# A change to a kernel

A Trainium2 kernel in raw Bass. Each change is traced through the code before it is run; then its result is given, and at the end why.

## The inputs

From the reference program:

~~~python
kernel_name = 'mk_adj_resnorm_d1_adj_r2_ecdd06'
_drawn_inputs = setup_inputs
def setup_inputs(seed: int=0):
    np.random.seed(seed)
    _w = jnp.asarray
    def _rec_inputs():
        import jax
        import jax.numpy as jnp
        _gk = jax.random.key(seed)
        x = 7.22e-05 + 1 * jax.random.normal(jax.random.fold_in(_gk, 1), (4096, 512), jnp.float32)
        _w = (1.0 + jnp.arange(4096, dtype=jnp.float32)) ** (-0.5)
        _w = _w / _w.mean()
        _pij = jnp.clip(0.000488281 * _w[:, None] * _w[None, :], 0.0, 1.0)
        _a = jax.random.uniform(jax.random.fold_in(_gk, 2), (4096, 4096)) < _pij
        _af = _a.astype(jnp.float32)
        adj = _af
        return (x, adj)
    x, adj = _rec_inputs()
    def _L0_gnn_setup():
        import jax, jax.numpy as jnp
        import numpy as np
        N = 4096
        D = 512
        key = jax.random.key(seed)
        ks = jax.random.split(key, 13)
        w_scale = 1.0 / np.sqrt(D)
        inp = {'query': jax.random.normal(ks[0], (N, D), dtype=jnp.float32), 'key': jax.random.normal(ks[1], (N, D), dtype=jnp.float32), 'value': jax.random.normal(ks[2], (N, D), dtype=jnp.float32), 'adj_matrix': jax.random.randint(ks[3], (N, N), 0, 2).astype(jnp.float32), 'Wq': jax.random.normal(ks[4], (D, D), dtype=jnp.float32) * w_scale, 'bq': jax.random.normal(ks[5], (D,), dtype=jnp.float32) * 0.01, 'Wk': jax.random.normal(ks[6], (D, D), dtype=jnp.float32) * w_scale, 'bk': jax.random.normal(ks[7], (D,), dtype=jnp.float32) * 0.01, 'Wv': jax.random.normal(ks[8], (D, D), dtype=jnp.float32) * w_scale, 'bv': jax.random.normal(ks[9], (D,), dtype=jnp.float32) * 0.01, 'Wm': jax.random.normal(ks[10], (D, D), dtype=jnp.float32) * w_scale, 'bm': jax.random.normal(ks[11], (D,), dtype=jnp.float32) * 0.01}
        return inp
    _L0_gnn_all = _L0_gnn_setup()
    _L0_gnn_in = {k: v for k, v in _L0_gnn_all.items() if k in ('key', 'value', 'Wq', 'bq', 'Wk', 'bk', 'Wv', 'bv', 'Wm', 'bm')}
    del _L0_gnn_all
    return {'x': x, 'adj': adj, 'L0_gnn_key': _L0_gnn_in['key'], 'L0_gnn_value': _L0_gnn_in['value'], 'L0_gnn_Wq': _L0_gnn_in['Wq'], 'L0_gnn_bq': _L0_gnn_in['bq'], 'L0_gnn_Wk': _L0_gnn_in['Wk'], 'L0_gnn_bk': _L0_gnn_in['bk'], 'L0_gnn_Wv': _L0_gnn_in['Wv'], 'L0_gnn_bv': _L0_gnn_in['bv'], 'L0_gnn_Wm': _L0_gnn_in['Wm'], 'L0_gnn_bm': _L0_gnn_in['bm']}
def setup_inputs(seed=0):
    import zlib
    import numpy as np
    out = dict(_drawn_inputs(seed))
    spreads = {}
    factors = {'L0_gnn_bq': 61.364, 'L0_gnn_bk': 64.0, 'L0_gnn_bv': 6.99, 'L0_gnn_bm': 6.509}
    for name, (base, spread) in spreads.items():
        noise = np.random.default_rng([zlib.crc32(name.encode()), seed]).standard_normal(out[name].shape)
        drawn = base * np.exp(spread * noise) if base else spread * noise
        out[name] = jnp.asarray(drawn.astype(out[name].dtype))
    for name, factor in factors.items():
        out[name] = (out[name] * factor).astype(out[name].dtype)
    return out
~~~

## The kernel

This version passes the check below. Parts that the changes do not touch are left out, as marked.

~~~python
from contextlib import ExitStack, contextmanager
import concourse.bass as bass
from concourse import mybir
F32 = mybir.dt.float32
BF16 = mybir.dt.bfloat16
I32 = mybir.dt.int32
ALU = mybir.AluOpType
ACT = mybir.ActivationFunctionType
AX_X = mybir.AxisListType.X
P = 128
N = 4096
D = 512
DC = D // P
T = N // P
G8 = 8
GK = N // G8
K4 = GK // P
CH = 3
SLOTS = CH * P
GS = SLOTS // G8
SPC = P // G8
MAXR = -(-GK // GS)
NB = N // 512
BT = 8
LB = T // BT
CELLS = BT * G8
PASSES = GS // 8
KV = 4
XB = 4
YB = 8
VS = 3
QB = 2
EARLY = 4
AB = 4
INV_SCALE = 1.0 / float(N) ** 0.5
MASKED = -1e9
TINY = 1e-5
C_ID = 0
C_DESC = C_ID + P
C_GRP = C_DESC + GK
C_SEL = C_GRP + P
C_BK = C_SEL + BT
C_BA = C_BK + 1
C_THR = C_BA + T
C_NEG = C_THR + MAXR - 1
C_EPS = C_NEG + 1
C_B = C_EPS + 1
C_TWO = C_B + 3 * DC
C_BV = C_TWO + 1
C_GRP2 = C_BV + 1
C_ALL = C_GRP2 + P
S_BETA = SLOTS - 2
S_REST = SLOTS - 1
def build(nc, adj_tiles, adj_cols, key, valueT, x, xT, wq, wk, wv, wmT, bm, consts, table, out):
    with ExitStack() as ctx:
        def sb(name, shape, dt=F32):
            return ctx.enter_context(nc.sbuf_tensor(name, shape, dt))
        def sem(name):
            return ctx.enter_context(nc.semaphore(name))
        bank = [ctx.enter_context(nc.psum_tensor(f"bank{i}", [P, 512], F32)) for i in range(8)]
# ... lines 61 to 69 left out
        M = sb("M", [P, DC, D])
# ... lines 71 to 91 left out
        O = big[:, :].rearrange("p (t d) -> p t d", t=T)
# ... lines 93 to 106 left out
        keyT_flat = keyT[:, :, :].rearrange("p a k -> p (a k)")
        at_beta, at_rest = (keyT_flat[:, i * 512:(i + 1) * 512].rearrange("p (e k) -> p e k", e=DC) for i in range(2))
        v_spare = keyT_flat[:, 1024:1536]
        bm_row = score[0:1, 0:D]
# ... lines 111 to 115 left out
        G = y_buf[:, 0:DC, :]
        v_part = sb("v_part", [P, NB, DC])
        v_col = sb("v_col", [P, DC])
        chunk_max = sb("chunk_max", [P, 2])
        new_max = sb("new_max", [P, 2])
# ... lines 121 to 162 left out
        abs_sb = sem("abs_sb")
        vsum_part = sem("vsum_part")
        v_col_sb = sem("v_col_sb")
        wide_sum_sb = sem("wide_sum_sb")
        v_ps = sem("v_ps")
        v_sb = sem("v_sb")
# ... lines 169 to 172 left out
        list_ps = sem("list_ps")
        left_sb = sem("left_sb")
        counted = sem("counted")
        took = sem("took")
        spread_sb = sem("spread_sb")
        spread_ps = sem("spread_ps")
        index_ready = sem("index_ready")
        half_ready = sem("half_ready")
        lead_sb = sem("lead_sb")
# ... lines 182 to 184 left out
        q_sb = sem("q_sb")
# ... lines 186 to 188 left out
        adjT_ps = sem("adjT_ps")
        adjT_sb = sem("adjT_sb")
        score_ps = sem("score_ps")
        prod_sb = sem("prod_sb")
# ... lines 193 to 253 left out
        FIRST = 18
        LIST_AT = {2: 6, 3: 14}
        COUNTS = 22
        UNITS = NB * DC
        AHEAD = DC + 1
        V_SLOT = (0, 1, 2, 0, 1, 2, 0, 1)
        V_USES = [V_SLOT.count(i) for i in range(VS)]
        def one_tile(ap, t):
            return ap[bass.ds(t, 1)].rearrange("a p d -> p (a d)")
        def wait_apart(eng, s, value):
            eng.wait_ge(s, value)
            eng.sem_inc(passed, 1)
        def trees_of(i):
            return [FIRST + i] if FIRST + i < T else []
        def list_step(i):
            for b, at in LIST_AT.items():
                if at <= i <= at + PASSES:
                    return b, i - at
            return None, None
        def sqrt_of(i):
            last = {T - 1: [T - 4, T - 3], T: [T - 2, T - 1]}
            return last[i] if i in last else list(range(i - 5, i - 1)) if i % 4 == 1 and 5 <= i < T - 1 else []
        def finish_of(i):
            return sqrt_of(i) if i >= T - 1 else sqrt_of(i - 1)
        def q_unit(i):
            return AHEAD + i if AHEAD + i < UNITS else None
        @contextmanager
        def overflow(eng):
            eng.wait_ge(rounds_ready, 1)
            n = eng.value_load(rounds_i[0:1, 0:1], min_val=0, max_val=MAXR)
            with eng.If(n > 0):
                eng.wait_ge(again, 1)
                yield n
        block = ctx.enter_context(nc.Block())
        @block.sync
        def _(sp):
            def load_xT(nb):
                sp.wait_ge(q_ps, DC * (nb - 1))
                sp.dma_start(col_buf[nb % 2], xT[nb]).then_inc(cols_in[nb % 2], 16)
            def load_x(t):
                if t >= XB:
                    sp.wait_ge(y_sb, t - XB + 1)
                sp.dma_start(x_buf[:, t % XB, :], x_tiles[t]).then_inc(x_in[t % XB], 16)
            def store(t):
                sp.wait_ge(fin_sb, t + 1)
                sp.dma_start(out_tiles[t], y_buf[:, t % YB, :]).then_inc(stored[t % YB], 16)
# ... lines 300 to 305 left out
            for t in range(XB):
                load_x(t)
            sp.wait_ge(v_ps, UNITS - DC)
            for nb in range(NB):
                sp.dma_start(table[nb * 512:(nb + 1) * 512, 0:D], key[nb * 512:(nb + 1) * 512, :]).then_inc(table_in, 16)
# ... lines 311 to 334 left out
        def _(pool):
            def gather(t):
                b = t % KV
                if t % BT == 0:
                    pool.wait_ge(index_ready, (t // BT + 1) * (2 * CH))
                if t >= KV:
                    pool.wait_ge(pv_ps, t - KV + 1)
# ... lines 342 to 347 left out
                if t >= KV:
                    gather_adj(t)
            def load_adj(t):
                if t >= AB:
                    pool.wait_ge(adj_used, t - AB + 1)
                pool.dma_start(adj_buf[t % AB], adj_tiles[t]).then_inc(adj_in[t % AB], 16)
            def gather_keys(t):
                for c in range(CH):
                    pool.indirect_dma_start(
                        kv[:, t, c, 0:D], None, key,
                        bass.IndirectOffsetOnAxis(index[:, t, c:c + 1], 0),
                        bounds_check=N - 1, oob_is_err=False,
                    ).then_inc(gathered[t], 16)
            def gather_values(t):
                for c in range(CH):
                    pool.indirect_dma_start(
                        kv[:, t, c, D:2 * D], None, table.rearrange("n (h d) -> (n h) d", h=2),
                        bass.IndirectOffsetOnAxis(half_index[:, t, c:c + 1], 0),
                        bounds_check=2 * N - 1, oob_is_err=False,
                    ).then_inc(v_gathered[t], 16)
            def gather_adj(t):
                b = t % KV
                if t >= KV:
                    pool.wait_ge(adjT_ps, t - KV + 1)
                for c in range(CH):
                    pool.indirect_dma_start(
                        adj_g[:, b, c, :], None, adj_cols,
                        bass.IndirectOffsetOnAxis(index[:, t, CH + c:CH + c + 1], 0),
                    ).then_inc(adj_gathered[b], 16)
            nc.gpsimd.memset(kv_flat[:, 0:kv_half], 0.0).then_inc(kv_zeroed, 1)
            pool.wait_ge(prep_ps, 1)
            for t in range(2):
                load_adj(t)
            for t, units in ((2, 1), (3, 2), (4, 4), (5, 6), (6, 8), (7, 10), (8, 12)):
                pool.wait_ge(v_ps, units)
                load_adj(t)
            pool.wait_ge(prep_ps, DC + 2)
            load_adj(9)
            pool.wait_ge(prep_ps, 2 * DC + 2)
            load_adj(10)
            pool.wait_ge(prep_ps, 2 * DC + 3)
            nc.gpsimd.memset(kv_flat[:, kv_half:2 * kv_half], 0.0).then_inc(kv_zeroed, 1)
            for t, units in ((11, 14), (12, 16), (13, 18), (14, 20)):
                pool.wait_ge(v_ps, units)
                load_adj(t)
            pool.wait_ge(kv_zeroed, 2)
            pool.wait_ge(index_ready, 2 * CH)
            for t in range(EARLY):
                gather_keys(t)
                gather_adj(t)
                if t + 15 < FIRST:
                    load_adj(t + 15)
            pool.wait_ge(spare_sb, KV)
            for i in range(VS):
                pool.wait_ge(v_stored[i], 16 * V_USES[i])
            pool.wait_ge(half_ready, CH)
            for t in range(EARLY):
                gather_values(t)
            for i in range(2):
                for t in trees_of(i):
                    load_adj(t)
            pool.wait_ge(table_in, 16 * NB)
            for i in range(1, T - KV + 1):
                for t in trees_of(i + 1):
                    load_adj(t)
                gather(i + KV - 1)
            with overflow(pool) as n:
                pool.wait_ge(g_zeroed, 1)
                with pool.Fori(0, n) as r:
                    with pool.Fori(0, NB) as nb:
                        block_no = r * NB + nb
                        for j in range(4):
                            it = block_no * 4 + j
                            if j == 0:
                                wait_apart(pool, g_index, r * (2 * CH * LB) + 2 * CH * LB)
                            wait_apart(pool, g_pv_ps, it + 1)
                            nc.gpsimd.tensor_copy(index_now[:, :],
                                                  index[:, bass.ds(nb * 4 + j, 1), :].rearrange("p a c -> p (a c)")
                                                  ).then_inc(g_copied, 1)
                            wait_apart(pool, g_copied, it + 1)
                            for c in range(CH):
                                pool.indirect_dma_start(
                                    adj_g[:, 0, c, :], None, adj_cols,
                                    bass.IndirectOffsetOnAxis(index_now[:, CH + c:CH + c + 1], 0),
                                ).then_inc(g_adj_in, 16)
                            for c in range(CH):
# ... lines 434 to 439 left out
        def _(pe):
            bias = [cst[:, C_B + i * DC:C_B + (i + 1) * DC] for i in range(3)]
            def value_rows(t):
                nb, k = t // DC, t % DC
                if t == 0:
                    pe.wait_ge(prep_sb, DC)
                if k == 0:
                    pe.wait_ge(cols_in[nb % 2], 16 * (nb // 2 + 1))
                if t >= 2:
                    pe.wait_ge(v_sb, t - 1)
                for d in range(DC):
                    mm = nc.tensor.matmul(bank[4 + t % 2][:, :], col_buf[nb % 2][:, d, k * P:(k + 1) * P], G[:, d, :],
                                          start=(d == 0), stop=(d == DC - 1))
                mm.then_inc(v_ps, 1)
            def project(u, ps, first=0, last=DC - 1):
                nb, a = u // DC, u % DC
                if a == 0 and first == 0:
                    pe.wait_ge(cols_in[nb % 2], 16 * ((NB + nb) // 2 + 1))
                for d in range(first, last + 1):
                    mm = nc.tensor.matmul(ps[:, :], M[:, d, a * P:(a + 1) * P], col_buf[nb % 2][:, d, :],
                                          start=(d == 0), stop=(d == DC - 1))
                if last == DC - 1:
                    mm.then_inc(q_ps, 1)
            def lists(b):
                pe.wait_ge(any_sb, (b + 1) * BT)
                for k in range(K4):
                    mm = nc.tensor.matmul(bank[7][0:CELLS, k * P:(k + 1) * P],
                                          any_[:, k, b * BT:(b + 1) * BT, :].rearrange("p t g -> p (t g)"),
                                          ident16[:, :], start=True, stop=True)
                mm.then_inc(list_ps, 1)
            def spread_slots(b):
                if b >= 1:
                    pe.wait_ge(index_ready, b * (2 * CH))
                if b == 1:
                    pe.wait_ge(half_ready, CH)
                for c in range(CH):
                    pe.wait_ge(spread_sb, b * CH + c + 1)
                    mm = nc.tensor.matmul(bank[2][:, c * BT:(c + 1) * BT], spread[:, c, :], tile_select,
                                          start=True, stop=True)
                mm.then_inc(spread_ps, 1)
# ... lines 480 to 487 left out
            pe.wait_ge(bm_in, 16)
            for e in range(DC):
                nc.tensor.matmul(bank[6][:, :], at_beta[:, e, :], m_right[:, e, :], start=(e == 0), stop=False)
            nc.tensor.matmul(bank[6][:, :], sel_beta[:, :], bm_row, start=False, stop=False)
            for t in range(3 * DC):
                value_rows(t)
            pe.wait_ge(weights_in, 32)
            for a in range(DC):
                for e in range(DC):
                    mm = nc.tensor.matmul(bank[a][:, :], w_left[:, e, a * P:(a + 1) * P], w_right[:, e, :],
                                          start=(e == 0), stop=(e == DC - 1))
                mm.then_inc(prep_ps, 1)
            pe.wait_ge(bias_dot, 1)
            nc.tensor.matmul(bank[7][:, 0:DC], ones[:, :], small[:, 0:DC], start=True, stop=True).then_inc(prep_ps, 1)
            pe.wait_ge(wide_bias_sb, 2 * DC)
            pe.wait_ge(prep_sb, DC + 2)
            for n, (w, wide) in enumerate(((w_left, wide_k), (w_right, wide_q))):
                for e in range(DC):
                    mm = nc.tensor.matmul(bank[n][:, :], wide[:, e, :], w[:, e, :], start=(e == 0), stop=(e == DC - 1))
                mm.then_inc(prep_ps, 1)
            for t in range(3 * DC, UNITS):
                value_rows(t)
                if t == 14:
                    pe.wait_ge(prep_sb, 2 * DC + 1)
                    lists(0)
                if t == 19:
                    pe.wait_ge(prep_sb, 2 * DC)
                    spread_slots(0)
                if t == 28:
                    lists(1)
            pe.wait_ge(wide_sum_sb, DC)
            for d in range(DC):
                mm = nc.tensor.matmul(bank[6][:, :], at_rest[:, d, :], G[:, d, :], start=False, stop=(d == DC - 1))
            mm.then_inc(spare_ps, 1)
            spread_slots(1)
            pe.wait_ge(v_sb, UNITS)
            pe.wait_ge(u_sb, DC)
            for u in range(AHEAD):
                if u >= 2:
                    pe.wait_ge(q_sb, u - 1)
                project(u, bank[4 + u % 2])
            pe.wait_ge(q_sb, AHEAD)
            pe.wait_ge(spare_sb, KV)
            def keys(t):
                pe.wait_ge(gathered[t % KV], (t // KV + 1) * (16 * CH))
                if t >= 1:
                    pe.wait_ge(keyT_sb, t * CH)
                for c in range(CH):
                    for a in range(DC):
                        mm = nc.tensor.transpose(key_bank[c][:, a * P:(a + 1) * P], kv[:, t % KV, c, a * P:(a + 1) * P],
                                                 ident)
                    mm.then_inc(keyT_ps, 1)
            def adj_transposes(t):
                pe.wait_ge(adj_gathered[t % KV], (t // KV + 1) * (16 * CH))
                if t >= 1:
                    pe.wait_ge(adjT_sb, t)
                if t == 0:
                    pe.wait_ge(index_ready, 2 * (2 * CH))
                elif t >= 2 and list_step(t - 2)[1] == PASSES:
                    pe.wait_ge(index_ready, (list_step(t - 2)[0] + 1) * (2 * CH))
                elif t == COUNTS + 2:
                    pe.wait_ge(lead_sb, 2)
                for c in range(CH):
                    mm = nc.tensor.transpose(bank[2][:, c * P:(c + 1) * P], adj_g[:, t % KV, c, :], ident)
                mm.then_inc(adjT_ps, 1)
            def scores(t):
                pe.wait_ge(keyT_sb, (t + 1) * CH)
                pe.wait_ge(q_sb, (t // 4 + 1) * DC)
                if t >= 1:
                    pe.wait_ge(prod_sb, t)
                for a in range(DC):
                    mm = nc.tensor.matmul(bank[3][:, 0:SLOTS], qT[:, t // 4 % QB, a, t % 4 * P:(t % 4 + 1) * P],
                                          keyT[:, a, :], start=(a == 0), stop=(a == DC - 1))
                mm.then_inc(score_ps, 1)
            def prob_transposes(t):
                pe.wait_ge(weight_sb, t + 1)
                pe.wait_ge(denom_sb, t + 1)
                if t >= 1:
                    pe.wait_ge(probT_sb, t)
                for c in range(CH):
                    mm = nc.tensor.transpose(bank[4][:, c * P:(c + 1) * P], score[:, c * P:(c + 1) * P], ident)
                mm.then_inc(probT_ps, 1)
            def values(t):
                pe.wait_ge(probT_sb, t + 1)
                if t < EARLY:
                    pe.wait_ge(v_gathered[t], 16 * CH)
                if t >= 1:
                    pe.wait_ge(y_sb, t)
                for c in range(CH):
                    mm = nc.tensor.matmul(bank[5][:, :], probT[:, c * P:(c + 1) * P], kv[:, t % KV, c, D:2 * D],
                                          start=(c == 0), stop=(c == CH - 1))
                mm.then_inc(pv_ps, 1)
            keys(0)
            adj_transposes(0)
            for i in range(T + 1):
                b, step = list_step(i)
                if i < T:
                    scores(i)
                if step == 0:
                    pe.wait_ge(q_sb, q_unit(i - 1) + 1)
                    lists(b)
                if i >= 1:
                    values(i - 1)
                if i + 1 < T:
                    keys(i + 1)
                    adj_transposes(i + 1)
                u = q_unit(i)
                if u is not None:
                    pe.wait_ge(q_sb, u)
                    if step == 0:
                        pe.wait_ge(left_sb, b + 1)
                    project(u, bank[7], 0, 1)
                if i < T:
                    prob_transposes(i)
                if u is not None:
                    project(u, bank[7], 2, 3)
                if step == PASSES:
                    pe.wait_ge(adjT_sb, i + 2)
                    spread_slots(b)
                if i == COUNTS:
                    pe.wait_ge(adjT_sb, i + 2)
                    pe.wait_ge(lead_sb, 1)
                    nc.tensor.matmul(bank[2][0:1, 384:512], small[:, 44:45], ident, start=True, stop=True
                                     ).then_inc(lead_ps, 1)
            with overflow(pe) as n:
                pe.sem_inc(g_pv_ps, 1)
                with pe.Fori(0, n) as r:
                    for b in range(LB):
                        for c in range(CH):
                            wait_apart(pe, g_spread_sb, r * (LB * CH) + (b * CH + c + 1))
                            nc.tensor.matmul(bank[6][:, (b * CH + c) * BT:(b * CH + c + 1) * BT], g_spread[:, c, :],
                                             tile_select, start=True, stop=True).then_inc(g_spread_ps, 1)
                    wait_apart(pe, g_index, r * (2 * CH * LB) + 2 * CH * LB)
                    with pe.Fori(0, NB) as nb:
                        block_no = r * NB + nb
                        wait_apart(pe, g_xT_in, block_no * 16 + 16)
                        for a in range(DC):
                            wait_apart(pe, g_q_sb, block_no * DC + (a + 1))
                            for d in range(DC):
                                mm = nc.tensor.matmul(bank[7][:, :], M[:, d, a * P:(a + 1) * P], g_xT[:, d, :],
                                                      start=(d == 0), stop=(d == DC - 1))
                            mm.then_inc(g_q_ps, 1)
                        wait_apart(pe, g_q_sb, block_no * DC + (DC + 1))
                        for j in range(4):
                            it = block_no * 4 + j
                            wait_apart(pe, g_kv_in, it * (16 * CH) + 16 * CH)
                            for c in range(CH):
                                for a in range(DC):
                                    mm = nc.tensor.transpose(key_bank[c][:, a * P:(a + 1) * P],
                                                             kv[:, 0, c, a * P:(a + 1) * P], ident)
                                mm.then_inc(g_keyT_ps, 1)
                            wait_apart(pe, g_adj_in, it * (16 * CH) + 16 * CH)
                            for c in range(CH):
                                mm = nc.tensor.transpose(bank[2][:, c * P:(c + 1) * P], adj_g[:, 0, c, :], ident)
# ... lines 642 to 663 left out
        def _(act):
            def load_cols(j):
                act.dma_start(col_buf[j % 2], valueT[j] if j < NB else xT[j - NB]).then_inc(cols_in[j % 2], 16)
            def copy_value(t):
                nb, k = t // DC, t % DC
                act.wait_ge(v_ps, t + 1)
                slot = V_SLOT[nb]
                uses = V_SLOT[:nb].count(slot)
                if k == 0 and uses:
                    act.wait_ge(v_stored[slot], 16 * uses)
                nc.scalar.activation(v_out[slot][:, k, :], bank[4 + t % 2][:, :], ACT.Copy).then_inc(v_sb, 1)
                if k == DC - 1:
                    act.wait_ge(vsum_part, t + 1)
                    load_cols(nb + 2)
                    act.wait_ge(v_sb, t + 1)
                    act.dma_start(table_blocks[nb][:, :, D:2 * D], v_out[slot]).then_inc(v_stored[slot], 16)
            def add_values(nb, d):
                act.wait_ge(cols_in[nb % 2], 16 * (nb // 2 + 1))
                if nb + d:
                    act.wait_ge(vsum_part, nb * DC + d)
                nc.scalar.activation(v_spare, col_buf[nb % 2][:, d, :], ACT.Copy,
                                     accum_out=v_part[:, nb, d:d + 1]).then_inc(vsum_part, 1)
            for e in range(DC):
                act.dma_start(m_right[:, e, :], wmT[e * P:(e + 1) * P, :]).then_inc(weights2_in[e], 16)
            load_cols(0)
            load_cols(1)
            for a in range(DC):
                act.wait_ge(prep_ps, a + 1)
                nc.scalar.activation(G[:, a, :], bank[a][:, :], ACT.Copy).then_inc(prep_sb, 1)
            for t in range(UNITS):
                add_values(t // DC, t % DC)
                copy_value(t)
# ... lines 696 to 708 left out
            def copy_q(u, ps):
                nb, a = u // DC, u % DC
                act.wait_ge(q_ps, u + 1)
                if u == 0:
                    act.wait_ge(u_sb, DC)
                if u in (0, DC):
                    act.wait_ge(v_stored[2 if u == 0 else 0], 16 * V_USES[2 if u == 0 else 0])
                if nb >= QB:
                    act.wait_ge(score_ps, (nb - QB + 1) * 4)
                nc.scalar.activation(qT[:, nb % QB, a, :], ps[:, :], ACT.Identity, bias=u_col[:, a:a + 1]
                                     ).then_inc(q_sb, 1)
            for u in range(AHEAD):
                copy_q(u, bank[4 + u % 2])
            def copy_keys(t):
                if t >= 1:
                    act.wait_ge(score_ps, t)
                for c in range(CH):
                    act.wait_ge(keyT_ps, t * CH + c + 1)
                    nc.scalar.activation(keyT[:, :, c * P:(c + 1) * P],
                                         key_bank[c][:, :].rearrange("p (a k) -> p a k", a=DC), ACT.Copy
                                         ).then_inc(keyT_sb, 1)
            def copy_adj(t):
                act.wait_ge(adjT_ps, t + 1)
                if t >= 1:
                    act.wait_ge(prod_sb, t)
                nc.scalar.activation(adjT[:, :], bank[2][:, 0:SLOTS], ACT.Copy).then_inc(adjT_sb, 1)
            def sizes(t):
                act.wait_ge(prod_sb, t + 1)
                nc.scalar.activation(size[:, :], score[:, 0:SLOTS], ACT.Abs).then_inc(abs_sb, 1)
            def exps(t):
                p = t % 2
                act.wait_ge(new_max_sb, t + 1)
                if t >= 2:
                    act.wait_ge(denom_sb, t - 1)
                nc.scalar.activation(score[:, 0:SLOTS], score[:, 0:SLOTS], ACT.Exp, bias=new_max[:, p:p + 1],
                                     accum_out=p_sum[:, p:p + 1]).then_inc(exp_sb, 1)
            def copy_prob(t):
                act.wait_ge(probT_ps, t + 1)
                if t >= 1:
                    act.wait_ge(pv_ps, t)
                nc.scalar.activation(probT[:, :], bank[4][:, 0:SLOTS], ACT.Copy).then_inc(probT_sb, 1)
            def roots(ts):
                act.wait_ge(mean_sb, ts[-1] + 1)
                nc.scalar.activation(std[:, ts[0]:ts[-1] + 1], mean_var[:, ts[0]:ts[-1] + 1, 1], ACT.Sqrt,
                                     bias=cst[:, C_EPS:C_EPS + 1]).then_inc(std_sb, 1)
            def finish(t, i):
                act.wait_ge(shift_sb, sum(1 for k in range(i if i < T - 1 else i + 1) if sqrt_of(k)))
                nc.scalar.activation(y_buf[:, t % YB, :], y_buf[:, t % YB, :], ACT.Identity, bias=shift[:, t:t + 1],
                                     scale=rstd[:, t:t + 1]).then_inc(fin_sb, 1)
# ... lines 758 to 811 left out
        def _(dve):
# ... lines 813 to 815 left out
            dve.wait_ge(filled, 2)
            nc.vector.memset(at_rest, 0.0).then_inc(filled, 1)
            nc.vector.memset(at_beta, 0.0).then_inc(filled, 1)
            nc.vector.memset(sel_beta[:, :], 0.0).then_inc(filled, 1)
# ... lines 820 to 827 left out
            def reduce_tile(t):
                dve.wait_ge(adj_in[t % AB], 16 * (t // AB + 1))
                if t >= 1:
                    dve.wait_ge(tree, 3 * t)
                nc.vector.tensor_tensor(t1, adj_buf[t % AB][:, 0:2048], adj_buf[t % AB][:, 2048:4096], ALU.logical_or
                                        ).then_inc(adj_used, 1)
                dve.wait_ge(adj_used, t + 1)
                nc.vector.tensor_tensor(t2, t1[:, 0:1024], t1[:, 1024:2048], ALU.max).then_inc(tree, 1)
                dve.wait_ge(tree, 3 * t + 1)
                nc.vector.tensor_tensor(t3, t2[:, 0:512], t2[:, 512:1024], ALU.max).then_inc(tree, 1)
                dve.wait_ge(tree, 3 * t + 2)
                if t >= 1:
                    dve.wait_ge(any_sb, t)
                nc.vector.tensor_tensor(t4, t3[:, 0:256], t3[:, 256:512], ALU.max).then_inc(tree, 1)
                dve.wait_ge(tree, 3 * t + 3)
                nc.vector.tensor_reduce(any_[:, :, t, :], t4.rearrange("p (r k g) -> p k g r", r=8, k=K4), AX_X, ALU.max
                                        ).then_inc(any_sb, 1)
            def number(b):
                dve.wait_ge(list_ps, b + 1)
                nc.vector.scalar_tensor_tensor(left[:, b, :], bank[7][0:CELLS, :], 0.0, descending, ALU.is_gt, ALU.mult
                                               ).then_inc(left_sb, 1)
            def count(b):
                dve.wait_ge(left_sb, b + 1)
                if b >= 1:
                    dve.wait_ge(spread_sb, b * CH)
                    dve.wait_ge(took, b * (2 * PASSES))
                nc.vector.tensor_scalar(lw, left[:, b, :], 0.0, cst[0:CELLS, C_TWO:C_TWO + 1], ALU.is_gt, ALU.add,
                                        accum_out=small[0:CELLS, 40 + b:41 + b]).then_inc(counted, 1)
                dve.wait_ge(counted, b + 1)
            def take_8(b, i):
                k = b * (2 * PASSES) + 2 * i
                src = left[:, b, :] if i == 0 else lw
                if i:
                    dve.wait_ge(took, k)
                nc.vector.max(slots[:, 8 * i:8 * i + 8], src).then_inc(took, 1)
                dve.wait_ge(took, k + 1)
                nc.vector.match_replace(lw, slots[:, 8 * i:8 * i + 8], src, 0.0).then_inc(took, 1)
            def spread_out(b):
                if b >= 1:
                    dve.wait_ge(spread_ps, b)
                for c in range(CH):
                    nc.vector.tensor_tensor(spread[:, c, :].rearrange("p (g s) -> p g s", g=G8),
                                            last_mask if c == CH - 1 else group_mask,
                                            slots[:, c * SPC:(c + 1) * SPC].unsqueeze(1).broadcast_to([CELLS, G8, SPC]),
                                            ALU.mult).then_inc(spread_sb, 1)
            def index_slots(b):
                dve.wait_ge(spread_ps, b + 1)
                tiles = slice(b * BT, (b + 1) * BT)
                for c in range(CH):
                    v = bank[2][:, c * BT:(c + 1) * BT]
                    nc.vector.tensor_scalar(index[:, tiles, c], v, -float(G8), cst[:, C_BK:C_BK + 1],
                                            ALU.mult, ALU.add).then_inc(index_ready, 1)
                    nc.vector.scalar_tensor_tensor(index[:, tiles, CH + c], v, -float(G8 * T),
                                                   cst[:, C_BA + b * BT:C_BA + (b + 1) * BT],
                                                   ALU.mult, ALU.add).then_inc(index_ready, 1)
                    if b == 0:
                        nc.vector.tensor_scalar(half_index[:, :, c], v[:, 0:EARLY], -2.0 * G8, cst[:, C_BV:C_BV + 1],
                                                ALU.mult, ALU.add).then_inc(half_ready, 1)
            def count_rounds():
                dve.wait_ge(counted, LB)
                nc.vector.tensor_reduce(small[:, 44:45], small[:, 40:40 + LB], AX_X, ALU.max).then_inc(lead_sb, 1)
                dve.wait_ge(lead_ps, 1)
                nc.vector.tensor_reduce(small[0:1, 45:46], bank[2][0:1, 384:512], AX_X, ALU.max).then_inc(lead_sb, 1)
                dve.wait_ge(lead_sb, 2)
                nc.vector.tensor_scalar(small[0:1, 46:46 + MAXR - 1], cst[0:1, C_THR:C_THR + MAXR - 1],
                                        small[0:1, 45:46], 0.0, ALU.is_lt, ALU.add, accum_out=small[0:1, 60:61]
                                        ).then_inc(lead_sb, 1)
                dve.wait_ge(lead_sb, 3)
                nc.vector.tensor_scalar(small[0:1, 61:62], small[0:1, 60:61], 0.0, small[0:1, 60:61], ALU.is_gt, ALU.add
                                        ).then_inc(lead_sb, 1)
                dve.wait_ge(lead_sb, 4)
                nc.vector.tensor_copy(rounds_i[:, :], small[0:1, 61:62]).then_inc(rounds_ready, 1)
            def key_bias(t):
                dve.wait_ge(x_in[t % XB], 16 * (t // XB + 1))
                if t >= 1:
                    dve.wait_ge(c_sb, t)
                nc.vector.tensor_tensor_reduce(c_prod, x_buf[:, t % XB, :], w_row[:, :], 1.0, kappa[:, 0:1], ALU.mult,
                                               ALU.add, accum_out=c_cols[:, t:t + 1]).then_inc(c_sb, 1)
            def bias_columns():
                dve.wait_ge(prep_ps, 2 * DC + 3)
                for a in range(DC):
                    if a:
                        dve.wait_ge(u_sb, a)
                    nc.vector.tensor_tensor_reduce(c_prod[:, 0:P], bank[1][:, a * P:(a + 1) * P], ident, INV_SCALE, 0.0,
                                                   ALU.mult, ALU.add, accum_out=u_col[:, a:a + 1]).then_inc(u_sb, 1)
            for t in range(FIRST):
                reduce_tile(t)
                if t == 2:
                    for wide, n in ((wide_q, 0), (wide_k, 1)):
                        for e in range(DC):
                            nc.vector.tensor_scalar(wide[:, e, :], ones[:, :], cst[:, C_B + n * DC + e:C_B + n * DC + e + 1],
                                                    None, ALU.mult).then_inc(wide_bias_sb, 1)
                if t == 10:
                    bias_columns()
                    number(0)
                    count(0)
                    for k in range(PASSES):
                        take_8(0, k)
                    spread_out(0)
                if t == 13:
                    index_slots(0)
                if t == 17:
                    number(1)
                    count(1)
                    for k in range(PASSES):
                        take_8(1, k)
                    spread_out(1)
            dve.wait_ge(vsum_part, UNITS)
            nc.vector.tensor_reduce(v_col[:, :], v_part[:, :, :].rearrange("p b d -> p d b"), AX_X, ALU.add
                                    ).then_inc(v_col_sb, 1)
            dve.wait_ge(v_col_sb, 1)
            for d in range(DC):
                nc.vector.tensor_copy(at_rest[:, d, P - 1:P], v_col[:, d:d + 1]).then_inc(wide_sum_sb, 1)
            index_slots(1)
            dve.wait_ge(prep_sb, 2 * DC + 2)
            key_bias(0)
            def soften(t):
                p = t % 2
                dve.wait_ge(score_ps, t + 1)
                dve.wait_ge(adjT_sb, t + 1)
                dve.wait_ge(c_sb, t + 1)
                if t >= 1:
                    dve.wait_ge(probT_ps, t)
                s = score[:, 0:SLOTS]
                nc.vector.scalar_tensor_tensor(s, bank[3][:, 0:SLOTS], c_cols[:, t:t + 1], adjT[:, :],
                                               ALU.add, ALU.mult).then_inc(prod_sb, 1)
                dve.wait_ge(abs_sb, t + 1)
                nc.vector.tensor_scalar(size[:, :], size[:, :], TINY, MASKED, ALU.is_lt, ALU.mult).then_inc(tiny_sb, 1)
                dve.wait_ge(tiny_sb, t + 1)
                nc.vector.tensor_tensor_reduce(s, s, size[:, :], 1.0, 2 * MASKED, ALU.add, ALU.max,
                                               accum_out=chunk_max[:, p:p + 1]).then_inc(max_sb, 1)
                dve.wait_ge(max_sb, t + 1)
                nc.vector.tensor_scalar(new_max[:, p:p + 1], chunk_max[:, p:p + 1], -1.0, -MASKED, ALU.mult, ALU.min
                                        ).then_inc(new_max_sb, 1)
            def weigh(t):
                p = t % 2
                rest, total = score[:, S_REST:S_REST + 1], score[:, S_BETA:S_BETA + 1]
                dve.wait_ge(exp_sb, t + 1)
                nc.vector.tensor_scalar(score[:, 0:S_BETA], score[:, 0:S_BETA], rest, None, ALU.subtract
                                        ).then_inc(weight_sb, 1)
                nc.vector.scalar_tensor_tensor(total, rest, float(N - SLOTS), p_sum[:, p:p + 1], ALU.mult, ALU.add
                                               ).then_inc(denom_sb, 1)
                dve.wait_ge(denom_sb, t + 1)
                nc.vector.reciprocal(r_denom[:, t:t + 1], total).then_inc(r_denom_sb, 1)
            def normalise(t):
                y = y_buf[:, t % YB, :]
                dve.wait_ge(pv_ps, t + 1)
                if t == DC:
# ... lines 976 to 979 left out
                nc.vector.scalar_tensor_tensor(y, bank[5][:, :], r_denom[:, t:t + 1], x_buf[:, t % XB, :],
                                               ALU.mult, ALU.add).then_inc(y_sb, 1)
                dve.wait_ge(y_sb, t + 1)
                if t >= 1:
                    dve.wait_ge(mean_sb, t)
                nc.vector.bn_stats(stats[:, :], y).then_inc(stats_sb, 1)
                dve.wait_ge(stats_sb, t + 1)
                nc.vector.bn_aggr(mean_var[:, t, :], stats[:, :]).then_inc(mean_sb, 1)
            def scales(i, ts):
                a, b = ts[0], ts[-1] + 1
                n = sum(1 for k in range(i) if sqrt_of(k))
                dve.wait_ge(std_sb, n + 1)
                nc.vector.reciprocal(rstd[:, a:b], std[:, a:b]).then_inc(rstd_sb, 1)
                dve.wait_ge(rstd_sb, n + 1)
                nc.vector.scalar_tensor_tensor(shift[:, a:b], mean_var[:, a:b, 0], -1.0, rstd[:, a:b], ALU.mult, ALU.mult
                                               ).then_inc(shift_sb, 1)
            for i in range(T + 1):
                b, step = list_step(i)
                if i < T:
                    soften(i)
                if step == 0:
                    number(b)
                if i < T:
                    weigh(i)
                if i >= 1:
                    normalise(i - 1)
                for t in trees_of(i):
                    reduce_tile(t)
                if step == 0:
                    count(b)
                if step is not None and step < PASSES:
                    take_8(b, step)
                if step == PASSES - 1:
                    spread_out(b)
                if i + 1 < T:
                    key_bias(i + 1)
                if step == PASSES:
                    index_slots(b)
                if sqrt_of(i):
                    scales(i, sqrt_of(i))
                if i == COUNTS:
                    count_rounds()
            with overflow(dve) as n:
                dve.sem_inc(g_o, 1)
                dve.sem_inc(g_took, 1)
                nc.vector.memset(big[:, :], 0.0).then_inc(g_left, 1)
                nc.vector.memset(neg_max, -MASKED).then_inc(g_left, 1)
                nc.vector.memset(denom[:, :], 0.0).then_inc(g_left, 1)
                dve.wait_ge(g_left, 3)
                dve.sem_inc(g_zeroed, 1)
                with dve.Fori(0, n) as r:
                    for b in range(LB):
                        for i in range(PASSES):
                            k = b * (2 * PASSES) + 2 * i
                            wait_apart(dve, g_took, r * (LB * 2 * PASSES) + (k + 1))
                            nc.vector.max(slots[:, 8 * i:8 * i + 8], left[:, b, :]).then_inc(g_took, 1)
                            wait_apart(dve, g_took, r * (LB * 2 * PASSES) + (k + 2))
                            nc.vector.match_replace(left[:, b, :], slots[:, 8 * i:8 * i + 8], left[:, b, :], 0.0
                                                    ).then_inc(g_took, 1)
                        for c in range(CH):
                            nc.vector.tensor_tensor(g_spread[:, c, :].rearrange("p (g s) -> p g s", g=G8), group_mask,
                                                    slots[:, c * SPC:(c + 1) * SPC].unsqueeze(1)
                                                    .broadcast_to([CELLS, G8, SPC]), ALU.mult).then_inc(g_spread_sb, 1)
                        wait_apart(dve, g_spread_ps, r * (LB * CH) + (b + 1) * CH)
                        tiles = slice(b * BT, (b + 1) * BT)
                        for c in range(CH):
                            v = bank[6][:, (b * CH + c) * BT:(b * CH + c + 1) * BT]
                            nc.vector.tensor_scalar(index[:, tiles, c], v, -float(G8), cst[:, C_BK:C_BK + 1],
                                                    ALU.mult, ALU.add).then_inc(g_index, 1)
                            nc.vector.scalar_tensor_tensor(index[:, tiles, CH + c], v, -float(G8 * T),
                                                           cst[:, C_BA + b * BT:C_BA + (b + 1) * BT],
                                                           ALU.mult, ALU.add).then_inc(g_index, 1)
                    with dve.Fori(0, NB) as nb:
                        block_no = r * NB + nb
                        for j in range(4):
# ... lines 1055 to 1058 left out
                            nc.vector.scalar_tensor_tensor(score[:, 0:SLOTS], bank[3][:, 0:SLOTS], c_cols[:, bass.ds(col, 1)],
                                                           adjT[:, :], ALU.add, ALU.mult).then_inc(g_soft, 1)
                            wait_apart(dve, g_soft, it * 4 + 1)
                            nc.vector.tensor_scalar(size[:, :], score[:, 0:SLOTS], TINY, MASKED, ALU.is_lt, ALU.mult
# ... lines 1063 to 1067 left out
                            nc.vector.tensor_tensor_reduce(score[:, 0:SLOTS], score[:, 0:SLOTS], size[:, :], 1.0, 2 * MASKED,
                                                           ALU.add, ALU.max, accum_out=chunk_max[:, 0:1]
                                                           ).then_inc(g_soft, 1)
                            wait_apart(dve, g_soft, it * 4 + 4)
# ... lines 1072 to 1078 left out
                            nc.vector.scalar_tensor_tensor(l_add[:, :], p_rest[:, 0:1], -float(SLOTS), p_sum[:, 0:1],
                                                           ALU.mult, ALU.add).then_inc(g_state, 1)
                            nc.vector.tensor_copy(neg_max[:, bass.ds(col, 1)], new_max[:, 0:1]).then_inc(g_state, 1)
                            wait_apart(dve, g_state, it * 3 + 2)
                            nc.vector.scalar_tensor_tensor(denom[:, bass.ds(col, 1)], denom[:, bass.ds(col, 1)],
                                                           alpha[:, 0:1], l_add[:, :], ALU.mult, ALU.add
                                                           ).then_inc(g_state, 1)
                            wait_apart(dve, g_state, it * 3 + 3)
                            wait_apart(dve, g_pv_ps, it + 2)
                            acc = O[:, bass.ds(col, 1), :].rearrange("p a d -> p (a d)")
                            nc.vector.scalar_tensor_tensor(acc, acc, alpha[:, 0:1], bank[5][:, :], ALU.mult, ALU.add
                                                           ).then_inc(g_o, 1)
                            wait_apart(dve, g_o, it + 2)
# ... lines 1092 to 1098 left out
                dve.wait_ge(g_p_all, 2)
                nc.vector.scalar_tensor_tensor(denom[:, :], rstd[:, :], float(N), denom[:, :], ALU.mult, ALU.add
                                               ).then_inc(g_denom, 1)
                dve.wait_ge(g_denom, 1)
                nc.vector.reciprocal(r_denom[:, :], denom[:, :]).then_inc(g_denom, 1)
                dve.wait_ge(g_denom, 2)
                with dve.Fori(0, T) as t:
                    wait_apart(dve, g_x_in, t * 16 + 16)
                    nc.vector.scalar_tensor_tensor(g_y, g_vsum, rstd[:, bass.ds(t, 1)],
                                                   O[:, bass.ds(t, 1), :].rearrange("p a d -> p (a d)"),
                                                   ALU.mult, ALU.add).then_inc(g_on, 1)
                    nc.vector.tensor_tensor(g_x, g_x, g_beta, ALU.add).then_inc(g_chain, 1)
                    wait_apart(dve, g_chain, t * 4 + 1)
                    wait_apart(dve, g_on, t + 1)
                    nc.vector.scalar_tensor_tensor(g_y, g_y, r_denom[:, bass.ds(t, 1)], g_x,
                                                   ALU.mult, ALU.add).then_inc(g_chain, 1)
                    wait_apart(dve, g_chain, t * 4 + 2)
                    nc.vector.bn_stats(stats[:, :], g_y).then_inc(g_chain, 1)
# ... lines 1117 to 1156 left out
def kernel(x, adj, L0_gnn_key, L0_gnn_value, L0_gnn_Wq, L0_gnn_bq, L0_gnn_Wk, L0_gnn_bk, L0_gnn_Wv, L0_gnn_bv,
# ... lines 1158 to 1165 left out
    args = {n: nc.dram_tensor(n, a.shape, mybir.dt.from_np(a.dtype), kind="ExternalInput").ap()
            for n, a in arrays.items()}
    out = nc.dram_tensor("out", (N, D), F32, kind="ExternalOutput").ap()
    table = nc.dram_tensor("table", (N, 2 * D), F32).ap()
# ... lines 1170 to 1173 left out
~~~

## The check

Each version is built for the chip and then run in the instruction-level simulator with its race detector on. The run must end, and the outputs must be finite and agree with the reference within bounds. A version can fail by a data race, a semaphore race, a deadlock, NaN or inf, wrong values, a read of memory that it has not written, or a refusal by the build. The simulator fills memory that was never written with NaN and refuses most reads of bytes that still belong to an earlier tile.

## Change 1, to the kernel above

~~~diff
--- before.py
+++ after.py
@@ -387,7 +387,7 @@
             load_adj(10)
             pool.wait_ge(prep_ps, 2 * DC + 3)
             nc.gpsimd.memset(kv_flat[:, kv_half:2 * kv_half], 0.0).then_inc(kv_zeroed, 1)
-            for t, units in ((11, 14), (12, 16), (13, 18), (14, 20)):
+            for t, units in ((11, 13), (12, 15), (13, 17), (14, 19), (15, 21)):
                 pool.wait_ge(v_ps, units)
                 load_adj(t)
             pool.wait_ge(kv_zeroed, 2)
@@ -395,8 +395,8 @@
             for t in range(EARLY):
                 gather_keys(t)
                 gather_adj(t)
-                if t + 15 < FIRST:
-                    load_adj(t + 15)
+                if t + 16 < FIRST:
+                    load_adj(t + 16)
             pool.wait_ge(spare_sb, KV)
             for i in range(VS):
                 pool.wait_ge(v_stored[i], 16 * V_USES[i])
@@ -519,7 +519,6 @@
             for d in range(DC):
                 mm = nc.tensor.matmul(bank[6][:, :], at_rest[:, d, :], G[:, d, :], start=False, stop=(d == DC - 1))
             mm.then_inc(spare_ps, 1)
-            spread_slots(1)
             pe.wait_ge(v_sb, UNITS)
             pe.wait_ge(u_sb, DC)
             for u in range(AHEAD):
@@ -542,6 +541,8 @@
                 if t >= 1:
                     pe.wait_ge(adjT_sb, t)
                 if t == 0:
+                    pe.wait_ge(index_ready, 2 * CH)
+                elif t == 3:
                     pe.wait_ge(index_ready, 2 * (2 * CH))
                 elif t >= 2 and list_step(t - 2)[1] == PASSES:
                     pe.wait_ge(index_ready, (list_step(t - 2)[0] + 1) * (2 * CH))
@@ -604,6 +605,9 @@
                 if step == PASSES:
                     pe.wait_ge(adjT_sb, i + 2)
                     spread_slots(b)
+                if i == 1:
+                    pe.wait_ge(adjT_sb, i + 2)
+                    spread_slots(1)
                 if i == COUNTS:
                     pe.wait_ge(adjT_sb, i + 2)
                     pe.wait_ge(lead_sb, 1)
@@ -910,8 +914,17 @@
                         dve.wait_ge(u_sb, a)
                     nc.vector.tensor_tensor_reduce(c_prod[:, 0:P], bank[1][:, a * P:(a + 1) * P], ident, INV_SCALE, 0.0,
                                                    ALU.mult, ALU.add, accum_out=u_col[:, a:a + 1]).then_inc(u_sb, 1)
+            def value_sums():
+                dve.wait_ge(vsum_part, UNITS)
+                nc.vector.tensor_reduce(v_col[:, :], v_part[:, :, :].rearrange("p b d -> p d b"), AX_X, ALU.add
+                                        ).then_inc(v_col_sb, 1)
+                dve.wait_ge(v_col_sb, 1)
+                for d in range(DC):
+                    nc.vector.tensor_copy(at_rest[:, d, P - 1:P], v_col[:, d:d + 1]).then_inc(wide_sum_sb, 1)
             for t in range(FIRST):
                 reduce_tile(t)
+                if t == FIRST - 3:
+                    value_sums()
                 if t == 2:
                     for wide, n in ((wide_q, 0), (wide_k, 1)):
                         for e in range(DC):
@@ -926,19 +939,11 @@
                     spread_out(0)
                 if t == 13:
                     index_slots(0)
-                if t == 17:
-                    number(1)
-                    count(1)
-                    for k in range(PASSES):
-                        take_8(1, k)
-                    spread_out(1)
-            dve.wait_ge(vsum_part, UNITS)
-            nc.vector.tensor_reduce(v_col[:, :], v_part[:, :, :].rearrange("p b d -> p d b"), AX_X, ALU.add
-                                    ).then_inc(v_col_sb, 1)
-            dve.wait_ge(v_col_sb, 1)
-            for d in range(DC):
-                nc.vector.tensor_copy(at_rest[:, d, P - 1:P], v_col[:, d:d + 1]).then_inc(wide_sum_sb, 1)
-            index_slots(1)
+            number(1)
+            count(1)
+            for k in range(PASSES):
+                take_8(1, k)
+            spread_out(1)
             dve.wait_ge(prep_sb, 2 * DC + 2)
             key_bias(0)
             def soften(t):
@@ -1015,6 +1020,8 @@
                     key_bias(i + 1)
                 if step == PASSES:
                     index_slots(b)
+                if i == 1:
+                    index_slots(1)
                 if sqrt_of(i):
                     scales(i, sqrt_of(i))
                 if i == COUNTS:
~~~

### Trace

1. The diff, hunk by hunk.
 - Pool: tiles 11 to 14 are loaded one value row earlier, and tile 15 joins them at `v_ps` 21 (`adj_buf`, `adj_in`, `adj_used`).
 - Pool: the early gather loop now loads tiles 16 and 17 instead of 15, 16 and 17.
 - PE: `spread_slots(1)` leaves the place after the `spare_ps` matmuls (bank 2, `spread_ps`).
 - PE: `adj_transposes(0)` waits for `index_ready` 6, and `adj_transposes(3)` waits for 12.
 - PE: at i == 1, `adjT_sb` 3 is awaited and then `spread_slots(1)` runs.
 - DVE: `value_sums()` runs after `reduce_tile(15)` (`vsum_part`, `v_col`, `at_rest`, `wide_sum_sb`).
 - DVE: `number(1)`, `count(1)`, `take_8(1, k)` and `spread_out(1)` come after the whole tile loop (bank 7, `left`, `lw`, `slots`, `spread`).
 - DVE: `index_slots(1)` moves to the end of iteration i == 1 (bank 2, `index`).

2. Does the earlier loading stall Pool? With AB = 4, `load_adj(11)` waits for `adj_used` 8, `load_adj(14)` for 11 and `load_adj(15)` for 12. Count 12 is posted by `reduce_tile(11)`, whose tile is already loaded. `v_ps` 21 is posted by `value_rows(20)`, which follows `spread_slots(0)` on PE. That call needs `spread_sb` 3, posted by DVE after `reduce_tile(10)`. The chain only runs forward. Tiles 16 and 17 need `adj_used` 13 and 14; they follow `index_ready` 6, which DVE posts after `reduce_tile(13)`. The slots are 15 % 4 = 3, 16 % 4 = 0 and 17 % 4 = 1, each freed by the count that is awaited.

3. Can `value_sums` deadlock? It waits for `vsum_part` 32. ACT posts the last of these in `add_values(7, 3)`, after `copy_value(30)`, which needs `v_ps` 31. PE reaches row 30 only after `lists(1)` at t == 28, which needs `any_sb` 16. `reduce_tile(15)` posts 16, and `if t == FIRST - 3` puts the sums at t = 15 after that call. Tile 15 is loaded at `v_ps` 21, before row 28. The cycle is therefore open. With the old place for tile 15 the load would also have needed only `index_ready` 6. There is no hang here.

4. Who writes `at_rest`? DVE clears it at the start, and the four copies post `wide_sum_sb` to 4 before PE reads it. The sums read `v_part` after all 32 increments. The move changes no byte.

5. Bank 2 at `adj_transposes(0)`: the old wait was `index_ready` 12, the new one 6. In `index_slots(0)` the sixth increment comes before the last `half_index` instruction, which still reads bank 2. Is that read ordered before the transposes? PE earlier passes `pe.wait_ge(wide_sum_sb, DC)`. DVE posts these counts from t = 15, after `index_slots(0)` at t == 13. The Trainium skill states that the VectorE queue is strict FIFO, so those later posts follow the read. It warns that a dependent read on the same engine still needs a semaphore, but here the fact needed is only that an earlier read has finished; DVE's own waits on `v_col_sb` and `tree` lie between. This place closes.

6. Bank 2 around i == 1. PE runs `adj_transposes(2)` in iteration 1, then waits for `adjT_sb` 3, which is `copy_adj(2)`, the reader of those columns. Then `spread_slots(1)` needs `index_ready` 6, `half_ready` 3 and `spread_sb` 6. It writes 24 columns and posts `spread_ps` 2. DVE's `index_slots(1)` waits for that and raises `index_ready` to 12. `adj_transposes(3)` in iteration 2 waits for 12. For a hang: `copy_adj(2)` needs `prod_sb` 2, from `soften(1)`, which precedes `index_slots(1)` on DVE. Part of ACT's loop is left out, but the step == PASSES case uses the same `adjT_sb` i + 2 form. The order holds.

7. Is `index` ready in time? Tiles 0 to 7 use b = 0. `gather(8)` waits for `index_ready` 12, since 8 % BT == 0 gives 2 * 6. Tiles 4 to 7 use entries written before count 6. This also closes.

8. The removed call took its waits with it: `index_ready` 6, `half_ready` 3 and `spread_sb` 4 to 6. What else did `spread_sb` 6 order? DVE posts it in `spread_out(1)`, after `number(1)` and `count(1)`, which waits for `left_sb` 2. So the old PE passed that point only after `number(1)` had read bank 7:
 `left[:, b, :], bank[7][0:CELLS, :], 0.0, descending`.
 Which later PE instruction writes bank 7? The first is `project(u, bank[7], 0, 1)` at i = 0, with u = AHEAD + 0 = 5. It runs `start=(d == 0)` over all 128 partitions and 512 columns. Does any wait still place it after `number(1)`?

9. PE's waits between `lists(1)` and `project(5, ...)`, in order, but for those on `cols_in`, whose loads ACT issues:
 - `wide_sum_sb` 4: DVE at t = 15, before `reduce_tile(16)`, hence before `number(1)`.
 - `v_sb` 32 and `q_sb` up to 5: ACT; `u_sb` 4: DVE at t == 10.
 - `spare_sb` 4: its producer is not printed; it follows `spare_ps`.
 - `gathered[0]`, `adj_gathered[0]`, `index_ready` 6: Pool's gathers and DVE at t == 13.
 - `keyT_sb` 3 and `adjT_sb` 1: `copy_keys(0)` and `copy_adj(0)`, where neither takes the `t >= 1` waits.
 - `gathered[1]` and `adj_gathered[1]`; before them Pool's `load_adj(16)` needs only `adj_used` 13.
 - In `project`'s branch: `pe.wait_ge(q_sb, u)`, value 5, already met; `left_sb` only `if step == 0`, and `list_step(0)` gives None.
 The first printed waits on DVE work after `number(1)` are `weight_sb` 1 and `denom_sb` 1 in `prob_transposes(0)`, which PE issues after `project(u, bank[7], 0, 1)`.

10. Can the two meet in time? `number(1)` follows `reduce_tile(16)` and `reduce_tile(17)`, whose tiles Pool loads between the early gathers. PE meanwhile needs only the first two tiles' gathers and ACT's copies. Nothing orders the TensorE write and the VectorE read of bank 7. The Trainium skill states that a TensorE write and a VectorE read of one bank and quadrant must be kept apart by semaphore. If the write comes first, the `list_ps` data is gone and the lists for tiles 8 to 15 are wrong as well.

11. The remaining buffers: `count(2)` at i = 6 waits for `spread_sb` 6 and `took` 24, both posted before the main loop. `spread_out(2)` waits for `spread_ps` 2, posted at i == 1. `lists(2)` at i = 6 comes after bank 7's `q_sb` wait.

12. Weighing: loads, sums and bank 2 close. Bank 7 is left with an unordered write by `project(5, bank[7], 0, 1)` against the read in `number(1)`, because the wait on `spread_sb` 6 moved behind it. A race detector needs no unlucky timing to see this. The forecast is a data race on bank 7, ahead of any wrong values that would follow from it.

Verdict before the run: it fails with a data race (chance of passing: 6 in 100).

### Result

The version failed with a data race.

~~~text
PsumBankConflict: PSUM bank conflict (core 0): PE WRITE(bank7) and the earlier DVE READ(bank7) both use PSUM bank 7, partitions 0-31, and nothing orders them: the earlier instruction is DVE instruction #150 and engine PE is only synchronized with DVE instructions through #139.
Prior Instruction I-4672 : DVE TensorScalarPtr wait:S[list_ps]>=2 out=[dt.float32@left_set+512:[[2048, 64], [1, 512]]] in=[dt.float32@bank7_set:[[512, 64], [1, 512]], 0, dt.float32@cst_set+128:[[963, 64], [1, 512]]] op0=AluOpType.is_gt reverse0=False op1=AluOpType.mult reverse1=False apply_transpose=False is_tensor_scalar_addr=False is_scalar_tensor_tensor=True is_tensor_tensor_scan=False negate_second_output=False  update:S[left_sb]++1
Current Instruction I-1534 :  PE Matmult wait:S[q_sb]>=5 out=[dt.float32@bank7_set:[[512, 128], [1, 512]]] in=[dt.float32@big_set+10240:[[16384, 128], [1, 512]], dt.float32@M_set+128:[[2048, 128], [1, 128]]] start_tensor_calc=True stop_tensor_calc=False tile_size=(128, 128) tile_position=(0, 0) 
~~~

## Trying a fix

Steps 8 to 10 found this: the PE write I-1534, with its `q_sb` 5 wait, is `project(5, bank[7], 0, 1)`, and DVE I-4672, waiting for `list_ps` 2, is `number(1)`. PE must wait for `left_sb` 2, which that read posts, just before the projection.

~~~diff
--- before.py
+++ after.py
@@ -598,4 +598,6 @@
                     if step == 0:
                         pe.wait_ge(left_sb, b + 1)
+                    if i == 0:
+                        pe.wait_ge(left_sb, 2)
                     project(u, bank[7], 0, 1)
                 if i < T:
~~~

`left_sb` 2 is posted by `number(1)` itself, so the write follows the read. `number(1)` needs tiles 16 and 17, loaded on `adj_used` 13 and 14, and `lists(1)`, already issued, so no cycle appears; count 3 comes later from the same engine. The bank 2 moves have counts that agree. The remaining risk is an aliased buffer in left-out lines that the old `spread_sb` 6 wait also protected. Chance of passing: 88 in 100.

The patched version passed the check.

The run confirms that `left_sb` 2 puts the projection behind the DVE read and that no cycle or further race appears; the version was not run on a chip. The patch cures the fault and keeps every hunk of the change. It gives up the overlap of `project(5, bank[7], 0, 1)` with the reduction of tiles 16 and 17. The same wait just before `keys(0)` would order it too. The forecast's aliasing doubt concerned left-out lines.

## Why change 1 failed

The PSUM page of the Trainium skill decides the case: a TensorE write and a VectorE read of one bank and quadrant at once raise `PSUM_COLLISION` on a chip, and a write that came first would destroy the lists. The actual timing there is not run. Before the change waits on three semaphores protected bank 7: `spread_sb` 4 to 6, `wide_sum_sb` 4 and, in `adj_transposes(0)`, `index_ready` 12, all posted after `number(1)`.

The trace in hindsight. The trace's forecast was right, and steps 8 and 9 decided it.

Step 9 left the producer of `spare_sb` open, since it is not printed; the message settles that it brings no such order. Step 6 rested partly on ACT's loop, which is left out.

The patched version passes with all hunks of the change in place, so the doubts over tile 15, `value_sums`, and bank 2 at `adj_transposes(0)` and at i == 1 are settled for the simulator, for the hunks together; no run tested one of them alone.

Step 12's reason is too narrow: it blames the moved `spread_sb` 6 wait alone, but two of the three earlier protections went with other hunks. Moving the value sums ahead of `number(1)` took one, and lowering the wait in `adj_transposes(0)` took the other.

To carry over. When a wait is moved or lowered, or its post is moved earlier, list what it also ordered for other banks: here waits that belonged to bank 2 and to the value sums kept the next bank 7 matmul behind DVE's read of bank 7, and the change undid all of them.
